# A change to a kernel

A Trainium2 kernel in raw Bass. Each change is traced through the code before it is run; then its result is given, and at the end why.

## The inputs

From the reference program:

~~~python
kernel_name = 'mk_xattn_ffn_d2_seqx_r8_7f602e'
~~~

The reference program's inputs, by name, type and shape:

~~~text
x: float32 [1, 1024, 128]
ctx_1024: float32 [1, 6404, 128]
mask_Bx1x1xS2_fk0: float32 [1, 1, 1, 6404]
L0_xattn_Wq: float32 [128, 128]
L0_xattn_bq: float32 [128]
L0_xattn_Wk: float32 [128, 128]
L0_xattn_bk: float32 [128]
L0_xattn_Wv: float32 [128, 128]
L0_xattn_bv: float32 [128]
L0_xattn_Wo: float32 [128, 128]
L0_xattn_bo: float32 [128]
L0_ffn_ws1: float32 [128, 128]
L0_ffn_bs1: float32 [128]
L0_ffn_ws2: float32 [128, 128]
L0_ffn_bs2: float32 [128]
L0_ffn_We1: float32 [31, 128, 128]
L0_ffn_Be1: float32 [31, 128]
L0_ffn_We2: float32 [31, 128, 128]
L0_ffn_Be2: float32 [31, 128]
L0_ffn_Wr: float32 [128, 31]
L0_ffn_br: float32 [31]
L1_xattn_w_sim: float32 [384]
L1_xattn_b_sim: float32 [1]
L1_xattn_W_qv: float32 [512, 128]
L1_xattn_b_qv: float32 [128]
L1_ffn_gate_w: float32 [128, 32]
L1_ffn_shared_gate_w: float32 [128, 256]
L1_ffn_shared_up_w: float32 [128, 256]
L1_ffn_shared_down_w: float32 [256, 128]
L1_ffn_routed_gate_w: float32 [32, 128, 256]
L1_ffn_routed_up_w: float32 [32, 128, 256]
L1_ffn_routed_down_w: float32 [32, 256, 128]
~~~

## The kernel

This version passes the check below. Parts that the changes do not touch are left out, as marked.

~~~python
from contextlib import ExitStack
import numpy as np
import concourse.bass as bass
from concourse import mybir
F32 = mybir.dt.float32
BF16 = mybir.dt.bfloat16
ALU = mybir.AluOpType
ACT = mybir.ActivationFunctionType
AX = mybir.AxisListType
P = 128
BANK = 512
TOKENS = 1024
DIM = 128
TT = TOKENS // P
KEYS = 6404
KT = -(-KEYS // P)
KEY_TAIL = KEYS - (KT - 1) * P
KPAD = KT * P
STEP_TILES = BANK // P
STEPS = -(-KT // STEP_TILES)
LAST_TILES = KT - (STEPS - 1) * STEP_TILES
HEADS = 16
DH = DIM // HEADS
GH = 4
GROUPS = HEADS // GH
STRIP = P // GH
SCALE = float(1.0 / np.sqrt(np.float32(DH)))
# ... lines 28 to 33 left out
HALF = TOKENS // 2
HT = HALF // P
UNITS = STEP_TILES * GH
LAST_UNITS = LAST_TILES * GH
PASS_UNITS = (STEPS - 1) * UNITS + LAST_UNITS
PROBS = 8
PV_LAG = 4
# ... lines 41 to 46 stand in the diff
    with engine.Fori(0, (STEPS - 3) // 2) as i:
        step(2 * i + 1, 1, STEP_TILES, i)
        step(2 * i + 2, 0, STEP_TILES, i + 1)
# ... lines 50 to 55 left out
def over_passes(engine, run):
    with engine.Fori(0, GROUPS - 1) as g:
# ... lines 58 to 63 left out
def build_program(nc, x, ctx_in, mask, wq, bq, wk, bk, wv, bv, wo, bo, ws1, bs1, ws2, bs2, we1, be1, we2, be2,
                  wr, br, w_sim, b_sim, w_qv, b_qv, gate_w, sh_gate, sh_up, sh_down, rt_gate, rt_up, rt_down, out):
    ctx = ExitStack()
    with ctx:
        def sb(name, shape, dt=F32):
            return ctx.enter_context(nc.sbuf_tensor(name, shape, dt))
        def sem(name):
            return ctx.enter_context(nc.semaphore(name))
        def dram(name, shape, dt):
            return nc.dram_tensor(name, shape, dt, kind="Internal").ap()
        experts0 = we1.shape[0]
        items0 = experts0 + 1
# ... lines 76 to 84 stand in the diff
        xn = sb("xn", [P, TT, DIM])
        xnT = sb("xnT", [P, TOKENS])
        turned = sb("turned", [P, TOKENS])
        c_nat = sb("c_nat", [P, KT, DIM])
        c_T = sb("c_T", [P, KPAD])
        v_nat = sb("v_nat", [P, KT, DIM])
        k_parts = sb("k_parts", [P, 3 * KPAD], BF16)
        sims = k_parts[:, 0:2 * KEYS].bitcast(F32)
        ke = [sb(f"ke{i}", [P, GH, BANK], BF16) for i in range(2)]
        km = [sb(f"km{i}", [P, GH, BANK], BF16) for i in range(2)]
        qe = [sb(f"qe{i}", [P, GH, HALF], BF16) for i in range(2)]
        qm = [sb(f"qm{i}", [P, GH, HALF], BF16) for i in range(2)]
        vs = [sb(f"vs{i}", [P, STEP_TILES, GH, STRIP]) for i in range(2)]
        probs = sb("probs", [P, PROBS, BANK])
# ... lines 99 to 101 left out
        zeros = sb("zeros", [P, BANK], BF16)
# ... lines 103 to 129 left out
        gates = sb("gates", [P, TT, 32])
        gatesT = acc_sb[0:32, :]
        gcol = sb("gcol", [P, 4, TT])
# ... lines 133 to 136 left out
        row_max = sb("row_max", [P, TT])
        ew = sb("ew", [P, P])
        w1s = ke[0][:, :, :].rearrange("p a b -> p (a b)").bitcast(F32)[:, 0:4 * P].rearrange("p (s n) -> p s n", s=4)
# ... lines 140 to 148 stand in the diff
        var_ready std_ready xn_ready turn_ready turn_copied
        ctxT_ready ctxT_copied k_ready k_read v_ready v_copied q_ready
        negmin_ready maskparts_ready kparts_ready qparts_ready mr_stored kst_mask qst_stored res_ready
        max_ready max_free negc_ready ct_ready cparts_ready run_maxed shift_chain den_ready at_ready o_ready
        weighed vs_free ke_free score_ready exp_done acc_copied vs_ready step_maxed
        qm_loaded qe_loaded crows_loaded ones_ready
        attn_ready x1_ready rl_ready lg_ready e_ready gates_ready gt_ready gt_copied b2_ready
# ... lines 156 to 162 stand in the diff
        kst_piece = [sem(f"kst_piece{i}") for i in range(len(PIECES))]
        kst_mask = sem("kst_mask_rows")
        kst_rest = sem("kst_rest")
        qe_loaded = [sem(f"qe_loaded{i}") for i in range(2)]
        qm_loaded = [sem(f"qm_loaded{i}") for i in range(2)]
        crows_loaded = [sem(f"crows_loaded{i}") for i in range(2)]
# ... lines 169 to 175 stand in the diff
        def col(v):
            return v.rearrange("(p a) -> p a", a=1)
        @block.sync
        def _(sp):
            sp.dma_start(x_nat[:, :, :], x[0].rearrange("(t p) d -> p t d", p=P)).then_inc(S["x_loaded"], 16)
            c_full = ctx_in[0, 0:(KT - 1) * P, :].rearrange("(t p) d -> p t d", p=P)
            for i in range(3):
                a, b = 16 * i, min(16 * i + 16, KT - 1)
                sp.dma_start(c_nat[:, a:b, :], c_full[:, a:b, :]).then_inc(ctx_loaded[i], 16)
            sp.dma_start(c_nat[:, 48:KT - 1, :], c_full[:, 48:KT - 1, :]).then_inc(ctx_loaded[3], 16)
            sp.wait_ge(S["tail_zeroed"], 1)
            sp.dma_start(c_nat[0:KEY_TAIL, KT - 1, :], ctx_in[0, (KT - 1) * P:KEYS, :]).then_inc(ctx_loaded[3], 16)
            loads = [(w_q[:, :], wq), (w_k[:, :], wk), (w_v[:, :], wv), (w_o[:, :], wo),
                     (cols[:, 0:1], col(bq)), (cols[:, 1:2], col(bk)), (bv_row[:, :], row(bv)), (bo_row[:, :], row(bo))]
            for dst, src in loads:
                sp.dma_start(dst, src).then_inc(S["w_loaded"], 16)
# ... lines 192 to 202 left out
            for dst, src in late:
                sp.dma_start(dst, src).then_inc(S["ffn_w_loaded"], 16)
# ... lines 205 to 208 left out
            for k in range(2):
                sp.dma_start(q_stack[:, ROW_MASK + 3 * k:ROW_MASK + 3 * k + 3, :],
                             const_rows[0:3 * HEADS, k * TOKENS:(k + 1) * TOKENS]).then_inc(S["qst_stored"], 16)
# ... lines 212 to 217 left out
            def store_keys(g, a, b, done):
                lo, hi = a * BANK, min(b * BANK, KPAD)
                for r, (part, _) in enumerate(PAIRS):
                    sp.dma_start(k_stack[g * GH:(g + 1) * GH, r * DH:(r + 1) * DH, lo:hi],
                                 k_parts[g * GH * DH:(g + 1) * GH * DH, part * KPAD + lo:part * KPAD + hi]).then_inc(done, 16)
# ... lines 223 to 236 left out
            def load_keys(dst, sems, g, s, slot, tiles):
# ... lines 238 to 257 left out
            def load_pass(g, half, more):
                N = 2 * g + half
                def step(s, slot, tiles, nth):
# ... lines 261 to 263 left out
                    sp.sem_inc(S["ke_free"], 1)
# ... lines 265 to 275 left out
                    load_qe(ng, nhalf)
                over_steps(sp, step)
# ... lines 278 to 283 stand in the diff
                for dst, src in sources:
                    sp.dma_start(dst, src).then_inc(wit_loaded[slot], 16)
            def routed(e, slot):
                load_item(e, slot, [
                    (w1s[:, slot, :], we1[bass.ds(e, 1), :, :].rearrange("a p n -> p (a n)")),
                    (w2s[:, slot, :], we2[bass.ds(e, 1), :, :].rearrange("a p n -> p (a n)")),
                    (b1s[:, slot:slot + 1], be1[bass.ds(e, 1), :].rearrange("a p -> p a"))])
            with sp.Fori(0, items0 // 4 - 1) as i:
                for k in range(4):
                    routed(4 * i + k, k)
# ... lines 294 to 314 stand in the diff
        def _(pool):
            pool.memset(ident[:, :], 0.0).then_inc(S["ident_done"], 1)
            pool.memset(c_nat[:, KT - 1, :], 0.0).then_inc(S["tail_zeroed"], 1)
            pool.memset(maskp[:, :], 3.0).then_inc(S["mask_padded"], 1)
            pool.wait_ge(S["ident_done"], 1)
            pool.affine_select(out=ident[:, :], in_=ident[:, :], compare_op=ALU.not_equal, fill=1.0, base=0,
                               pattern=[[-1, P]], channel_multiplier=1).then_inc(S["ident_done"], 1)
            pool.wait_ge(S["negmin_ready"], 1)
            pool.partition_all_reduce(small[:, 1:2], small[:, 0:1], P, bass.bass_isa.ReduceOp.max)\
# ... lines 324 to 327 left out
            pool.memset(zeros[:, :], 0.0)
            pool.memset(vs[0][:, :, :, :], 0.0)
            pool.memset(vs[1][:, :, :, :], 0.0).then_inc(S["slots_zeroed"], 1)
# ... lines 331 to 341 left out
            def stage(g, half, more):
                def step(s, slot, tiles, nth):
                    pool.wait_ge(S["weighed"], PASS_UNITS * (2 * g + half) + UNITS * before(s) + PROBS)
                    pool.sem_inc(S["vs_free"], 1)
                    src = v_nat[:, bass.ds(STEP_TILES * s, tiles), bass.ds(GH * DH * g, GH * DH)]
                    pool.tensor_copy(vs[slot][:, 0:tiles, :, 0:DH], src.rearrange("p t (h d) -> p t h d", d=DH))\
# ... lines 348 to 351 left out
            with pool.Fori(0, items0 // 4) as i:
                for k in range(4):
# ... lines 354 to 359 stand in the diff
                pool.tensor_copy(ew[:, :], turned[:, bass.ds(q * P, P)]).then_inc(S["ew_staged"], 1)
            with pool.Fori(0, TT) as q:
                stage_ew(q)
            pool.wait_ge(S["mrow_ready"], 1)
            pool.partition_all_reduce(small[:, 9:10], small[:, 8:9], P, bass.bass_isa.ReduceOp.max)\
                .then_inc(S["gmax_ready"], 1)
# ... lines 366 to 377 stand in the diff
            last.then_inc(S["turn_ready"], 1)
        @block.tensor
        def _(pe):
            pe.wait_ge(S["ident_done"], 2)
            def turn_ctx(s):
# ... lines 383 to 386 left out
                for k in range(key_tiles_of(s)):
                    last = pe.transpose(ps[:, s % 2, k * P:(k + 1) * P], c_nat[:, 4 * s + k, :], ident[:, :])
# ... lines 389 to 405 left out
            pe.wait_ge(S["turn_copied"], 2)
# ... lines 407 to 418 left out
            pe.sem_inc(S["weighed"], PROBS)
            pe.sem_inc(S["max_ready"], 1)
            def scores(U, u, slot, first, queries):
                t, h = u // GH, u % GH
                pe.wait_ge(S["exp_done"], U + u + (2 if slot == 0 and not first and u < 2 else 1))
# ... lines 424 to 438 left out
            def turn_shift(n):
                pe.wait_ge(S["negc_ready"], n + 1)
                pe.transpose(ps[0:GH * HT, 3, 0:P], neg_max[:, :], ident[:, :]).then_inc(S["ct_ready"], 1)
# ... lines 442 to 454 left out
            def run_pass(g, half, more):
# ... lines 456 to 468 left out
                def step(s, slot, tiles, nth):
                    units, U = tiles * GH, PASS_UNITS * N + UNITS * s
                    first, last = (isinstance(s, int) and s == k for k in (0, STEPS - 1))
# ... lines 472 to 506 left out
            pe.wait_ge(S["turn_copied"], 4)
# ... lines 508 to 513 left out
            pe.wait_ge(S["turn_copied"], 6)
# ... lines 515 to 529 left out
            pe.sem_inc(S["y_ready"], 8)
# ... lines 531 to 541 left out
            def item_weights(slot, turn_):
                pe.wait_ge(wit_loaded[slot], 48 * (turn_ + 1))
# ... lines 544 to 563 left out
            pe.wait_ge(S["turn_copied"], 8)
# ... lines 565 to 590 left out
            pe.sem_inc(S["sim_ready"], 1)
            pe.sem_inc(S["pt_ready"], 2)
            pe.sem_inc(S["hq_read"], 2)
# ... lines 594 to 615 left out
            pe.wait_ge(S["turn_copied"], 10)
            pe.wait_ge(S["wf_ready"], 2)
            for t in range(TT):
                cut = slice(t * P, (t + 1) * P)
                dst = ps[:, t // 4, (t % 4) * P:(t % 4 + 1) * P]
                pe.matmul(dst, xnT[:, cut], w_feat[:, 0, :], start=True, stop=False)
                pe.matmul(dst, turned[:, cut], w_feat[:, 1, :], start=False, stop=False)
                last = pe.matmul(dst, acc_sb[:, cut], w_feat[:, 2, :], start=False, stop=True)
            last.then_inc(S["f_ready"], 1)
            pe.wait_ge(S["xn_ready"], 4)
            turn(pe, xn, 6)
            pe.wait_ge(S["turn_copied"], 12)
            for t in range(TT):
# ... lines 629 to 675 stand in the diff
            def copy_turned(dst, bank):
                turns[0] += 1
                act.wait_ge(S["turn_ready"], turns[0])
                for half in range(2):
                    act.copy(dst[:, half * BANK:(half + 1) * BANK], ps[:, bank + half, :]).then_inc(S["turn_copied"], 1)
# ... lines 681 to 686 left out
            copy_turned(xnT, 6)
            for s in range(STEPS + 1):
                if s < STEPS:
                    w = key_tiles_of(s) * P
                    act.wait_ge(S["ctxT_ready"], s + 1)
                    act.copy(c_T[:, s * BANK:s * BANK + w], ps[:, s % 2, 0:w]).then_inc(S["ctxT_copied"], 1)
                if s:
# ... lines 694 to 702 left out
                    act.copy(v_nat[:, 4 * (s - 1):4 * (s - 1) + w // P, :],
                             ps[:, 4 + (s - 1) % 2, 0:w].rearrange("p (t n) -> p t n", n=DIM)).then_inc(S["v_copied"], 1)
            act.sem_inc(S["exp_done"], 3)
            act.wait_ge(S["qst_stored"], 16 * (len(PAIRS) + 2))
            def exp_pass(g, half, more):
                def step(s, slot, tiles, nth):
                    U = PASS_UNITS * (2 * g + half) + UNITS * s
                    first = isinstance(s, int) and s == 0
                    for u in range(tiles * GH):
                        act.wait_ge(S["score_ready"], U + u + 1)
                        act.wait_ge(S["weighed"], U + u + (1 + PROBS // 2 if first and u < PROBS // 2 else 1))
# ... lines 714 to 725 left out
            act.copy(gatesT[:, :], ps[0:32, 5:7, :].rearrange("p b n -> p (b n)")).then_inc(S["gt_copied"], 1)
            act.sem_inc(S["h_done"], 2)
# ... lines 728 to 741 left out
            def copy_sims(q, c):
                w = width(c)
                act.wait_ge(S["sim_ready"], STEPS * q + c + 2)
                act.copy(sims[:, c * BANK:c * BANK + w], ps[:, c % 2, 0:w]).then_inc(S["sim_copied"], 1)
            act.sem_inc(S["sim_copied"], 2)
# ... lines 747 to 758 left out
            with act.Fori(0, TT - 1) as q:
# ... lines 760 to 764 left out
            copy_turned(turned, 6)
            deviations()
            copy_turned(xnT, 6)
# ... lines 768 to 783 stand in the diff
            def link(ins):
                links[0] += 1
                ins.then_inc(S["chain"], 1)
                dve.wait_ge(S["chain"], links[0])
            norms = [0]
            def layernorm(src):
                norms[0] += 1
                for t in range(TT):
                    last = dve.bn_stats(stats[:, t, :], src[:, t, :])
                link(last)
                for t in range(TT):
                    last = dve.bn_aggr(mean_var[:, t, :], stats[:, t, :])
                link(last)
# ... lines 797 to 811 left out
            dve.memset(const_rows[:, TOKENS:2 * TOKENS], 0.0).then_inc(S["crow_done"], 1)
# ... lines 813 to 824 left out
            for half in range(2):
                dve.wait_ge(S["q_ready"], half + 1)
                cut = slice(half * BANK, (half + 1) * BANK)
# ... lines 828 to 833 left out
            for s in range(STEPS):
# ... lines 835 to 837 left out
                split(probs[:, s % 2, 0:w], probs[:, 5, 0:w], *parts).then_inc(S["kparts_ready"], 1)
                dve.wait_ge(S["kparts_ready"], s + 1)
            dve.sem_inc(S["max_free"], 2)
            dve.sem_inc(S["run_maxed"], 1)
            dve.sem_inc(S["o_ready"], 1)
            dve.sem_inc(S["acc_copied"], 1)
            def max_pass(n):
# ... lines 845 to 860 left out
                dve.tensor_scalar(neg_max[:, :], run_max[:, :], -1.0, None, ALU.mult).then_inc(S["negc_ready"], 1)
                dve.wait_ge(S["ct_ready"], n + 1)
                src = ps[0:GH * HT, 3, 0:P]
                hi, mid, lo = (shift_parts[:, a, :] for a in range(3))
                dve.tensor_copy(hi, src).then_inc(S["shift_chain"], 1)
                dve.wait_ge(S["shift_chain"], 3 * n + 1)
                dve.tensor_tensor(shift_f[:, :], src, hi, ALU.subtract).then_inc(S["shift_chain"], 1)
# ... lines 868 to 871 left out
            def normalise(g, half, n):
                dve.wait_ge(S["weighed"], PASS_UNITS * (n + 1) + PROBS)
                dve.tensor_copy(acc_sb[:, 0:HALF], ps[:, 7, :]).then_inc(S["acc_copied"], 1)
# ... lines 875 to 878 left out
                dve.tensor_tensor(xn[:, half * HT:(half + 1) * HT, bass.ds(GH * DH * g, GH * DH)]
                                  .rearrange("p t (h d) -> p t h d", d=DH), sums[:, :, :, 0:DH],
                                  rden[:, :, :].rearrange("p t (h a) -> p t h a", a=1).to_broadcast([P, HT, GH, DH]),
                                  ALU.mult).then_inc(S["o_ready"], 1)
# ... lines 883 to 907 left out
            dve.tensor_reduce(small[:, 24:32], lg[:, :, 0:E], AX.X, ALU.max, negate=True).then_inc(S["lg_ready"], 1)
# ... lines 909 to 919 left out
            dve.tensor_tensor(gates[:, :, 0:E], lg[:, :, 0:E], lg2[:, :, 0:E], ALU.subtract).then_inc(S["gates_ready"], 1)
            dve.wait_ge(S["b2_ready"], 1)
            link(dve.tensor_tensor(res[:, :, :], banks2(2), x_nat[:, :, :], ALU.add))
            dve.tensor_tensor(res[:, :, :], res[:, :, :], xn[:, :, :], ALU.add).then_inc(S["res1_ready"], 1)
            dve.wait_ge(S["res1_ready"], 1)
            dve.sem_inc(S["y_read"], 10)
            def add_items(i):
                for k in range(4):
                    dve.wait_ge(S["gcol_ready"], 4 * i + k + 1)
                    for half in range(2):
# ... lines 930 to 932 left out
                        for t in range(4):
                            tt = 4 * half + t
# ... lines 935 to 944 left out
            dve.wait_ge(S["turn_copied"], 8)
# ... lines 946 to 948 left out
            dve.sem_inc(S["pt_copied"], 2)
            dve.sem_inc(S["hq_ready"], 1)
# ... lines 951 to 957 left out
            def row_maximum(q):
                dve.wait_ge(S["cmax_ready"], STEPS * q + STEPS)
                dve.tensor_reduce(nmax1[:, 0:1], chunk_max[:, :], AX.X, ALU.max, negate=True).then_inc(S["nmax_ready"], 1)
                dve.wait_ge(S["nmax_ready"], q + 1)
                dve.tensor_copy(row_max[:, bass.ds(q, 1)], nmax1[:, 0:1]).then_inc(S["rmax_stored"], 1)
# ... lines 963 to 965 left out
            def co_tile(q, more):
# ... lines 967 to 979 left out
                dve.tensor_reduce(small[:, 4:5], dens[:, :], AX.X, ALU.add).then_inc(S["co_chain"], 1)
# ... lines 981 to 986 left out
                dve.tensor_scalar(res[:, bass.ds(q, 1), :].rearrange("p a n -> p (a n)"), ps[:, 4, 0:P], small[:, 5:6],
                                  None, ALU.mult).then_inc(S["hq_ready"], 1)
# ... lines 989 to 994 left out
            link(dve.tensor_tensor(row_max[:, :], rc, row_max[:, :], ALU.subtract))
            link(dve.tensor_scalar(row_max[:, :], row_max[:, :], bsim_row[:, 0:1], None, ALU.add))
            dve.tensor_reduce(small[:, 8:9], row_max[:, :], AX.X, ALU.max).then_inc(S["mrow_ready"], 1)
            dve.wait_ge(S["gmax_ready"], 1)
            dve.tensor_scalar(small[:, 12:13], small[:, 9:10], -1.0, None, ALU.mult).then_inc(S["gneg_ready"], 1)
            dve.wait_ge(S["bsum_ready"], 1)
            link(dve.reciprocal(small[:, 13:14], small[:, 11:12]))
            dve.tensor_scalar(small[:, 16:24], small[:, 16:24], small[:, 13:14], None, ALU.mult).then_inc(S["batt_ready"], 1)
            dve.wait_ge(S["hc_ready"], 1)
            link(dve.tensor_copy(small[:, 14:15], ps[:, 5, 64:65]))
            dve.scalar_tensor_tensor(out=w_feat[:, 0, :], in0=w_feat[:, 3, :], scalar=small[:, 14:15], in1=w_feat[:, 0, :],
                                     op0=ALU.mult, op1=ALU.add).then_inc(S["wf_ready"], 1)
            dve.wait_ge(S["turn_copied"], 10)
            dve.tensor_tensor(acc_sb[:, :], xnT[:, :], turned[:, :], ALU.mult).then_inc(S["wf_ready"], 1)
            dve.wait_ge(S["f_ready"], 1)
            link(dve.tensor_tensor(x_nat[:, :, :], banks2(0), x_nat[:, :, :], ALU.add))
            layernorm(x_nat)
            dve.wait_ge(S["lg1_ready"], 1)
            E1 = experts1
            for j in range(7):
                dve.memset(lg[:, :, E1 + j:E1 + j + 1], -1e30 * (j + 1))
                dve.memset(sel8[:, :, 1 + j:2 + j], -1e30 * (j + 1))
            link(dve.tensor_copy(lg[:, :, 0:E1], ps[:, 4, 0:TT * 32].rearrange("p (t e) -> p t e", e=32)))
            for t in range(TT):
                last = dve.max(top8[:, t, :], lg[:, t, 0:E1])
            link(last)
            dve.tensor_copy(sel8[:, :, 0:1], top8[:, :, 0:1]).then_inc(S["top1_ready"], 1)
            dve.wait_ge(S["top1_ready"], 1)
            for t in range(TT):
# ... lines 1024 to 1060 stand in the diff
        'L1_xattn_W_qv', 'L1_xattn_b_qv', 'L1_ffn_gate_w', 'L1_ffn_shared_gate_w', 'L1_ffn_shared_up_w',
        'L1_ffn_shared_down_w', 'L1_ffn_routed_gate_w', 'L1_ffn_routed_up_w', 'L1_ffn_routed_down_w']
_OUTS = [((1, 1024, 128), 'float32')]
# ... lines 1064 to 1080 left out
~~~

## The check

Each version is built for the chip and then run in the instruction-level simulator with its race detector on. The run must end, and the outputs must be finite and agree with the reference within bounds. A version can fail by a data race, a semaphore race, a deadlock, NaN or inf, wrong values, a read of memory that it has not written, or a refusal by the build. The simulator fills memory that was never written with NaN and refuses most reads of bytes that still belong to an earlier tile.

## Change 1, to the kernel above

~~~diff
--- before.py
+++ after.py
@@ -41,6 +41,7 @@
 SCORE_BANKS = 3
 PAIRS_STEP = GH * HT // 2
 PASS_PAIRS = STEPS * PAIRS_STEP
+RING = 8
 PIECES = [(0, 4), (4, 8), (8, 12), (12, 13)]
 def over_steps(engine, step):
     step(0, 0, STEP_TILES, 0)
@@ -76,9 +77,12 @@
         inter1 = sh_gate.shape[1]
         blocks1 = inter1 // P
         experts1 = rt_gate.shape[0]
+        tiles1 = -(-((TOKENS - experts1) // P + experts1) // RING) * RING
         k_stack = dram("k_stack", [HEADS, ROWS, KPAD], BF16)
         q_stack = dram("q_stack", [HEADS, ROWS, TOKENS], BF16)
         mask_rows = dram("mask_rows", [6, KPAD], BF16)
+        xs_sorted = dram("xs_sorted", [tiles1 * P, DIM], F32)
+        y_sorted = dram("y_sorted", [tiles1 * P, DIM], F32)
         ident = sb("ident", [P, P])
         x_nat = sb("x_nat", [P, TT, DIM])
         res = sb("res", [P, TT, DIM])
@@ -140,9 +144,35 @@
         w2s = ke[1][:, :, :].rearrange("p a b -> p (a b)").bitcast(F32)[:, 0:4 * P].rearrange("p (s n) -> p s n", s=4)
         hid = [probs[:, i, :] for i in range(2)]
         v_flat = v_nat[:, :, :].rearrange("p t n -> p (t n)")
-        wgs = v_flat[:, 0:4 * inter1].rearrange("p (s n) -> p s n", s=4)
-        wus = v_flat[:, 4 * inter1:8 * inter1].rearrange("p (s n) -> p s n", s=4)
-        wds = v_flat[:, 8 * inter1:12 * inter1].rearrange("p (s b n) -> p s b n", s=4, b=blocks1)
+        spare = k_parts[:, 2 * KPAD:3 * KPAD].bitcast(F32)
+        sh_gu = spare[:, 0:2 * inter1]
+        sh_d = spare[:, 2 * inter1:3 * inter1].rearrange("p (b n) -> p b n", b=blocks1)
+        xs_in = spare[:, 3 * inter1:3 * inter1 + RING * DIM].rearrange("p (s n) -> p s n", s=RING)
+        wgu = v_flat[:, 0:RING * 2 * inter1].rearrange("p (s n) -> p s n", s=RING)
+        wd = v_flat[:, RING * 2 * inter1:RING * 3 * inter1].rearrange("p (s b n) -> p s b n", s=RING, b=blocks1)
+        route0, route1 = (v[:, :, :, :].rearrange("p a b n -> p (a b n)") for v in vs)
+        tri = route0[:, 0:P]
+        ones = route0[:, P:2 * P]
+        fill_steps = route0[:, 2 * P:2 * P + TT]
+        tile_ids = route0[0:1, 3 * P:3 * P + tiles1]
+        tile_expert_f = route0[0:1, 3 * P + tiles1:3 * P + 2 * tiles1]
+        below = probs[:, 4:6, :].rearrange("p a n -> p (a n)")[:, 0:experts1 * experts1]\
+            .rearrange("p (e f) -> p e f", e=experts1)
+        pair_f = probs[:, 6:8, :].rearrange("p a n -> p (a n)")[:, 0:experts1 * experts1]\
+            .rearrange("p (e f) -> p e f", e=experts1)
+        tile_f = probs[:, 2:5, :].rearrange("p a n -> p (a n)")[0:1, 0:tiles1 * experts1]\
+            .rearrange("p (j e) -> p j e", j=tiles1)
+        counted = (TT + 1) * experts1
+        count = route1[:, 0:counted].rearrange("p (t e) -> p t e", e=experts1)
+        starts = route1[:, counted:counted + 4 * experts1]\
+            .rearrange("p (a e) -> p a e", e=experts1)
+        tile_expert = sb("tile_expert", [1, tiles1], mybir.dt.int32)
+        slot_f = sb("slot_f", [P, TT])
+        slot_of = sb("slot_of", [P, TT], mybir.dt.uint32)
+        xsT_t = [probs[:, 3, i * P:(i + 1) * P] for i in range(2)]
+        silu_t = [probs[:, 0, i * inter1:(i + 1) * inter1] for i in range(2)]
+        hid_t = [probs[:, 1, i * inter1:(i + 1) * inter1] for i in range(2)]
+        hidT_t = [probs[:, 2, i * inter1:(i + 1) * inter1] for i in range(2)]
         ps = ctx.enter_context(nc.psum_tensor("ps", [P, 8, BANK], F32))
         names = """ident_done tail_zeroed mask_padded minmask_done crow_done slots_zeroed
         x_loaded w_loaded mask_loaded ffn_w_loaded chain
@@ -156,7 +186,9 @@
         h_ready h_done y_ready y_read gcol_ready
         ew_ready ew_staged ew_free sim_ready sim_copied nmax_ready p_ready pt_ready pt_copied hq_ready hq_read
         rc_ready mrow_ready gmax_ready bexp_ready bsum_ready batt_ready hc_ready wf_ready f_ready x3_ready
-        lg1_ready sg_ready xs_ready gates1_ready gu_ready sg_done hd_ready y1_ready y1_read gcol1_ready
+        lg1_ready sg_ready xs_ready gates1_ready gu_ready sg_done hd_ready y1_ready y1_read
+        route_const xs_zeroed rank_ready slots_ready experts_ready scattered y_stored gathered
+        xt_ready xt_copied t_gu_ready t_sg_done t_hd_ready ht_ready ht_copied down_done y_copied sh_loaded
         res1_ready xn_attn out_stored cmax_ready rmax_stored co_chain gneg_ready top1_ready score1_ready""".split()
         S = {n: sem(n) for n in names}
         ctx_loaded = [sem(f"ctx_loaded{i}") for i in range(4)]
@@ -169,7 +201,7 @@
         ke_loaded = [sem(f"ke_loaded{i}") for i in range(2)]
         km_loaded = [sem(f"km_loaded{i}") for i in range(2)]
         wit_loaded = [sem(f"wit_loaded{i}") for i in range(4)]
-        wit1_loaded = [sem(f"wit1_loaded{i}") for i in range(4)]
+        tile_loaded = [sem(f"tile_loaded{i}") for i in range(RING)]
         block = ctx.enter_context(nc.Block())
         def row(v):
             return v.rearrange("(a n) -> a n", a=1).to_broadcast([P, v.shape[0]])
@@ -278,6 +310,9 @@
                 if more:
                     load_shift(ng, nhalf)
             over_passes(sp, load_pass)
+            zero_rows = zeros[:, 0:2 * DIM].bitcast(F32).rearrange("p (a n) -> p a n", a=1)
+            sp.dma_start(xs_sorted.rearrange("(j p) n -> p j n", p=P), zero_rows.to_broadcast([P, tiles1, DIM]))\
+              .then_inc(S["xs_zeroed"], 16)
             sp.wait_ge(S["attn_ready"], 1)
             def load_item(e, slot, sources):
                 sp.wait_ge(S["y_ready"], 2 * e + 2)
@@ -294,21 +329,33 @@
             for k in range(3):
                 routed(items0 - 4 + k, k)
             load_item(items0 - 1, 3, [(w1s[:, 3, :], ws1), (w2s[:, 3, :], ws2), (b1s[:, 3:4], col(bs1))])
+            for dst, src in [(sh_gu[:, 0:inter1], sh_gate), (sh_gu[:, inter1:2 * inter1], sh_up),
+                             (sh_d, sh_down.rearrange("(b p) n -> p b n", p=P))]:
+                sp.dma_start(dst, src).then_inc(S["sh_loaded"], 16)
             sp.wait_ge(S["f_ready"], 1)
-            def load_item1(e, slot, g_src, u_src, d_src):
-                sp.wait_ge(S["y1_ready"], 2 * e + 2)
-                sp.dma_start(wgs[:, slot, :], g_src).then_inc(wit1_loaded[slot], 16)
-                sp.dma_start(wus[:, slot, :], u_src).then_inc(wit1_loaded[slot], 16)
-                sp.dma_start(wds[:, slot, :, :], d_src).then_inc(wit1_loaded[slot], 16)
-            def routed1(e, slot):
-                load_item1(e + 1, slot, rt_gate[bass.ds(e, 1), :, :].rearrange("a p n -> p (a n)"),
-                           rt_up[bass.ds(e, 1), :, :].rearrange("a p n -> p (a n)"),
-                           rt_down[bass.ds(e, 1), :, :].rearrange("a (b p) n -> p (a b) n", p=P))
-            load_item1(0, 0, sh_gate, sh_up, sh_down.rearrange("(b p) n -> p b n", p=P))
-            with sp.Fori(0, experts1 // 4) as i:
-                for k in range(4):
-                    routed1(4 * i + k, (k + 1) % 4)
-            sp.wait_ge(S["y1_read"], 2 * (experts1 + 1) + 10)
+            sp.wait_ge(S["experts_ready"], 1)
+            sp.wait_ge(S["scattered"], 16 * TT)
+            def load_tile(j, slot):
+                e = nc.values_load(tile_expert[0:1, bass.ds(j, 1)], engines=(mybir.EngineType.SP,), min_val=0,
+                                   max_val=experts1 - 1)
+                sp.wait_ge(S["down_done"], j + 1)
+                for dst, src in [(xs_in[:, slot, :], xs_sorted[bass.ds(j * P, P), :]),
+                                 (wgu[:, slot, 0:inter1], rt_gate[bass.ds(e, 1), :, :].rearrange("a p n -> p (a n)")),
+                                 (wgu[:, slot, inter1:2 * inter1], rt_up[bass.ds(e, 1), :, :].rearrange("a p n -> p (a n)")),
+                                 (wd[:, slot, :, :], rt_down[bass.ds(e, 1), :, :].rearrange("a (b p) n -> p (a b) n", p=P))]:
+                    sp.dma_start(dst, src).then_inc(tile_loaded[slot], 16)
+            def store_ring(i):
+                sp.wait_ge(S["y_copied"], RING * i + RING + 2)
+                sp.dma_start(y_sorted[bass.ds(i * (RING * P), RING * P), :].rearrange("(k p) n -> p k n", p=P),
+                             c_nat[:, bass.ds(i * RING, RING), :]).then_inc(S["y_stored"], 16)
+            for k in range(RING):
+                load_tile(k, k)
+            with sp.Fori(0, tiles1 // RING - 1) as i:
+                for k in range(RING):
+                    load_tile(RING * i + RING + k, k)
+                store_ring(i)
+            store_ring(tiles1 // RING - 1)
+            sp.wait_ge(S["y1_read"], 2 + 10 + 2)
             sp.dma_start(out[0].rearrange("(t p) d -> p t d", p=P), x_nat[:, :, :]).then_inc(S["out_stored"], 16)
             sp.wait_ge(S["out_stored"], 16)
         @block.gpsimd
@@ -354,6 +401,17 @@
                     pool.wait_ge(S["y_read"], 2 * (4 * i + k) + 4)
                     pool.tensor_copy(gcol[:, k, :], gates[:, :, bass.ds(4 * i + k, 1)].rearrange("p t a -> p (t a)"))\
                         .then_inc(S["gcol_ready"], 1)
+            pool.memset(ones[:, :], 1.0)
+            pool.memset(tri[:, :], 1.0).then_inc(S["route_const"], 1)
+            pool.memset(below, 1.0).then_inc(S["route_const"], 1)
+            pool.iota(fill_steps[:, :], pattern=[[P, TT]], base=0, channel_multiplier=0, allow_small_or_imprecise_dtypes=True)
+            pool.iota(tile_ids[:, :], pattern=[[1, tiles1]], base=0, channel_multiplier=0,
+                      allow_small_or_imprecise_dtypes=True).then_inc(S["route_const"], 1)
+            pool.wait_ge(S["route_const"], 3)
+            pool.affine_select(out=tri[:, :], in_=tri[:, :], compare_op=ALU.is_gt, fill=0.0, base=0,
+                               pattern=[[1, P]], channel_multiplier=-1)
+            pool.affine_select(out=below, in_=below, compare_op=ALU.is_gt, fill=0.0, base=0,
+                               pattern=[[1, experts1], [-1, experts1]], channel_multiplier=0).then_inc(S["route_const"], 1)
             pool.wait_ge(S["ew_ready"], 1)
             def stage_ew(q):
                 pool.wait_ge(S["sim_ready"], STEPS * q + 1)
@@ -366,12 +424,17 @@
             pool.wait_ge(S["bexp_ready"], 1)
             pool.partition_all_reduce(small[:, 11:12], small[:, 10:11], P, bass.bass_isa.ReduceOp.add)\
                 .then_inc(S["bsum_ready"], 1)
-            pool.wait_ge(S["gates1_ready"], 1)
-            with pool.Fori(0, experts1 // 4) as i:
-                for k in range(4):
-                    pool.wait_ge(S["y1_read"], 2 * (4 * i + k) + 6)
-                    pool.tensor_copy(gcol[:, (k + 1) % 4, :], gates[:, :, bass.ds(4 * i + k, 1)].rearrange("p t a -> p (t a)"))\
-                        .then_inc(S["gcol1_ready"], 1)
+            pool.wait_ge(S["xs_zeroed"], 16)
+            pool.wait_ge(S["xs_ready"], 1)
+            pool.wait_ge(S["slots_ready"], 1)
+            for t in range(TT):
+                pool.indirect_dma_start(xs_sorted, bass.IndirectOffsetOnAxis(ap=slot_of[:, t:t + 1], axis=0),
+                                        res[:, t, :], None).then_inc(S["scattered"], 16)
+            pool.wait_ge(S["y_stored"], 16 * (tiles1 // RING))
+            for t in range(TT):
+                pool.indirect_dma_start(turned[:, t * P:(t + 1) * P], None, y_sorted,
+                                        bass.IndirectOffsetOnAxis(ap=slot_of[:, t:t + 1], axis=0))\
+                    .then_inc(S["gathered"], 16)
         def turn(pe, src, banks):
             for t in range(TT):
                 last = pe.transpose(ps[:, banks + t // 4, (t % 4) * P:(t % 4 + 1) * P], src[:, t, :], ident[:, :])
@@ -629,47 +692,76 @@
                 last = pe.matmul(ps[:, 4, t * 32:(t + 1) * 32], xnT[:, t * P:(t + 1) * P], w_gate1[:, :],
                                  start=True, stop=True)
             last.then_inc(S["lg1_ready"], 1)
-            pe.wait_ge(S["xs_ready"], 1)
-            turn(pe, res, 6)
-            pe.wait_ge(S["turn_copied"], 14)
-            def gate_up(n, half, blk, slot, tokens):
+            def gate_up(n, half, blk):
                 pe.wait_ge(S["hd_ready"], n + 1)
                 cut = slice(half * HALF, (half + 1) * HALF)
-                pe.matmul(ps[:, 2 * blk, :], wgs[:, slot, blk * P:(blk + 1) * P], tokens[:, cut], start=True, stop=True)
-                pe.matmul(ps[:, 2 * blk + 1, :], wus[:, slot, blk * P:(blk + 1) * P], tokens[:, cut], start=True, stop=True)\
-                  .then_inc(S["gu_ready"], 1)
-            def down(m, half, slot):
-                pe.wait_ge(S["hd_ready"], blocks1 * (m + 1) + 2)
-                pe.wait_ge(S["y1_read"], m + 9)
+                pe.matmul(ps[:, 2 * blk, :], sh_gu[:, blk * P:(blk + 1) * P], xnT[:, cut], start=True, stop=True)
+                pe.matmul(ps[:, 2 * blk + 1, :], sh_gu[:, inter1 + blk * P:inter1 + (blk + 1) * P], xnT[:, cut],
+                          start=True, stop=True).then_inc(S["gu_ready"], 1)
+            def down(half):
+                pe.wait_ge(S["hd_ready"], blocks1 * (half + 1) + 2)
                 for t in range(4):
                     for blk in range(blocks1):
                         last = pe.matmul(ps[:, 4 + half, t * P:(t + 1) * P], probs[:, 4 + 2 * half + blk, t * P:(t + 1) * P],
-                                         wds[:, slot, blk, :], start=(blk == 0), stop=(blk == blocks1 - 1))
+                                         sh_d[:, blk, :], start=(blk == 0), stop=(blk == blocks1 - 1))
                 last.then_inc(S["y1_ready"], 1)
-            def item1(e, slot, turn_, tokens, nxt):
-                for half in range(2):
-                    m = 2 * e + half
-                    if half == 0:
-                        gate_up(blocks1 * (m + 1), 1, 0, slot, tokens)
-                        gate_up(blocks1 * (m + 1) + 1, 1, 1, slot, tokens)
-                    elif nxt is not None:
-                        nslot, nturn = nxt
-                        pe.wait_ge(wit1_loaded[nslot], 48 * (nturn + 1))
-                        gate_up(blocks1 * (m + 1), 0, 0, nslot, turned)
-                        gate_up(blocks1 * (m + 1) + 1, 0, 1, nslot, turned)
-                    down(m, half, slot)
-            pe.sem_inc(S["y1_ready"], 8)
-            pe.wait_ge(wit1_loaded[0], 48)
-            for blk in range(blocks1):
-                gate_up(blk, 0, blk, 0, xnT)
-            item1(0, 0, 0, xnT, (1, 0))
-            with pe.Fori(0, experts1 // 4 - 1) as i:
-                for k in range(4):
-                    item1(4 * i + k + 1, (k + 1) % 4, i, turned, ((k + 2) % 4, i + (1 if k >= 2 else 0)))
-            last_i = experts1 // 4 - 1
-            for k in range(4):
-                item1(4 * last_i + k + 1, (k + 1) % 4, last_i, turned,
-                      ((k + 2) % 4, last_i + (1 if k >= 2 else 0)) if k < 3 else None)
+            pe.wait_ge(S["sh_loaded"], 48)
+            gate_up(0, 0, 0)
+            gate_up(1, 0, 1)
+            pe.wait_ge(S["route_const"], 4)
+            pe.wait_ge(S["gates1_ready"], 1)
+            pe.matmul(ps[:, 6, 0:TT * experts1], tri[:, :], gates[:, :, :].rearrange("p t e -> p (t e)"), start=True, stop=True)
+            pe.matmul(ps[:, 7, 0:TT * experts1], ones[:, :], gates[:, :, :].rearrange("p t e -> p (t e)"), start=True, stop=True)\
+              .then_inc(S["rank_ready"], 1)
+            gate_up(2, 1, 0)
+            gate_up(3, 1, 1)
+            down(0)
+            down(1)
+            def turn_tokens(j, slot, k, turn_):
+                pe.wait_ge(tile_loaded[slot], 64 * (turn_ + 1))
+                pe.wait_ge(S["xt_copied"], j + 1)
+                pe.transpose(ps[:, 6 + k % 2, 0:P], xs_in[:, slot, :], ident[:, :]).then_inc(S["xt_ready"], 1)
+            def tile_gate_up(j, slot, k):
+                pe.wait_ge(S["xt_copied"], j + 3)
+                pe.wait_ge(S["t_hd_ready"], j + 1)
+                pe.matmul(ps[:, k % 2, :], xsT_t[k % 2], wgu[:, slot, :], start=True, stop=True).then_inc(S["t_gu_ready"], 1)
+            def turn_hidden(j, k):
+                pe.wait_ge(S["t_hd_ready"], j + 3)
+                pe.wait_ge(S["ht_copied"], j + 1)
+                for blk in range(blocks1):
+                    last = pe.transpose(ps[:, 2 + k % 2, blk * P:(blk + 1) * P], hid_t[k % 2][:, blk * P:(blk + 1) * P],
+                                        ident[:, :])
+                last.then_inc(S["ht_ready"], 1)
+            def tile_down(j, slot, k):
+                pe.wait_ge(S["ht_copied"], j + 3)
+                pe.wait_ge(S["y_copied"], j + 1)
+                for blk in range(blocks1):
+                    last = pe.matmul(ps[:, 4 + k % 2, 0:P], hidT_t[k % 2][:, blk * P:(blk + 1) * P], wd[:, slot, blk, :],
+                                     start=(blk == 0), stop=(blk == blocks1 - 1))
+                last.then_inc(S["down_done"], 1)
+            def ring(i, first, last):
+                for k in range(RING):
+                    j = RING * i + k
+                    if not (last and k == RING - 1):
+                        tile_gate_up(j + 1, (k + 1) % RING, k + 1)
+                    if not (last and k >= RING - 2):
+                        turn_tokens(j + 2, (k + 2) % RING, k, i + (1 if k >= RING - 2 else 0))
+                    turn_hidden(j, k)
+                    if not (first and k == 0):
+                        tile_down(j - 1, (k - 1) % RING, k + 1)
+            pe.sem_inc(S["down_done"], RING)
+            pe.sem_inc(S["xt_ready"], 2)
+            pe.sem_inc(S["t_gu_ready"], 2)
+            pe.sem_inc(S["ht_ready"], 2)
+            pe.wait_ge(S["y1_read"], 2 + 10)
+            turn_tokens(0, 0, 0, 0)
+            turn_tokens(1, 1, 1, 0)
+            tile_gate_up(0, 0, 0)
+            ring(0, True, False)
+            with pe.Fori(1, tiles1 // RING - 1) as i:
+                ring(i, False, False)
+            ring(tiles1 // RING - 1, False, True)
+            tile_down(tiles1 - 1, RING - 1, 1)
         @block.scalar
         def _(act):
             turns = [0]
@@ -768,16 +860,32 @@
             act.wait_ge(S["top1_ready"], 1)
             act.activation(small[:, 48:56], top8[:, :, 0:1].rearrange("p t a -> p (t a)"), ACT.Sigmoid)\
                .then_inc(S["score1_ready"], 1)
-            copy_turned(turned, 6)
             act.sem_inc(S["sg_done"], 2)
-            def silus(n, blk):
+            for n in range(2 * blocks1):
+                blk = n % blocks1
                 act.wait_ge(S["gu_ready"], n + 1)
                 act.wait_ge(S["hd_ready"], n + 1)
                 act.activation(probs[:, blk, :], ps[:, 2 * blk, :], ACT.Silu).then_inc(S["sg_done"], 1)
-            with act.Fori(0, experts1 + 1) as e:
-                for half in range(2):
-                    for blk in range(blocks1):
-                        silus(2 * blocks1 * e + blocks1 * half + blk, blk)
+            act.sem_inc(S["xt_copied"], 2)
+            act.sem_inc(S["t_sg_done"], 2)
+            act.wait_ge(S["y1_read"], 2 + 10)
+            def copy_tokens(j, k):
+                act.wait_ge(S["xt_ready"], j + 3)
+                act.wait_ge(S["t_gu_ready"], j + 1)
+                act.copy(xsT_t[k % 2], ps[:, 6 + k % 2, 0:P]).then_inc(S["xt_copied"], 1)
+            def ring_values(i, last):
+                for k in range(RING):
+                    j = RING * i + k
+                    act.wait_ge(S["t_gu_ready"], j + 3)
+                    act.wait_ge(S["t_hd_ready"], j + 1)
+                    act.activation(silu_t[k % 2], ps[:, k % 2, 0:inter1], ACT.Silu).then_inc(S["t_sg_done"], 1)
+                    if not (last and k >= RING - 2):
+                        copy_tokens(j + 2, k)
+            copy_tokens(0, 0)
+            copy_tokens(1, 1)
+            with act.Fori(0, tiles1 // RING - 1) as i:
+                ring_values(i, False)
+            ring_values(tiles1 // RING - 1, True)
         @block.vector
         def _(dve):
             links = [0]
@@ -1024,37 +1132,79 @@
                 last = dve.match_replace(lg2[:, t, 0:E1 + 7], sel8[:, t, :], lg[:, t, 0:E1 + 7], 3e38)
             link(last)
             dve.tensor_scalar(gates[:, :, 0:E1], lg2[:, :, 0:E1], 3e38, None, ALU.is_equal).then_inc(S["gates1_ready"], 1)
-            dve.memset(gcol[:, 0, :], 1.0)
             dve.wait_ge(S["score1_ready"], 1)
             dve.tensor_tensor(res[:, :, :], xn[:, :, :],
                               small[:, 48:56].rearrange("p (t a) -> p t a", a=1).to_broadcast([P, TT, DIM]), ALU.mult)\
                .then_inc(S["xs_ready"], 1)
-            dve.wait_ge(S["xs_ready"], 1)
+            dve.wait_ge(S["rank_ready"], 1)
+            dve.wait_ge(S["route_const"], 4)
+            totals = ps[:, 7, 0:TT * E1].rearrange("p (t e) -> p t e", e=E1)
+            link(dve.memset(count[:, 0, :], 0.0))
+            for t in range(TT):
+                link(dve.tensor_tensor(count[:, t + 1, :], totals[:, t, :], count[:, t, :], ALU.add))
+            fills_of = pair_f[:, 0:TT, :].rearrange("p t e -> p (t e)").rearrange("p (e t) -> p e t", t=TT)
+            link(dve.tensor_tensor(fills_of, count[:, TT, :].rearrange("p (e a) -> p e a", a=1).to_broadcast([P, E1, TT]),
+                                   fill_steps[:, :].rearrange("p (a t) -> p a t", a=1).to_broadcast([P, E1, TT]), ALU.is_gt))
+            link(dve.tensor_reduce(starts[:, 0, :], fills_of, AX.X, ALU.add))
+            link(dve.tensor_tensor(pair_f, starts[:, 0:1, :].to_broadcast([P, E1, E1]), below, ALU.mult))
+            link(dve.tensor_reduce(starts[:, 1, :], pair_f, AX.X, ALU.add))
+            link(dve.tensor_scalar(starts[:, 3, :], starts[:, 1, :], float(P), None, ALU.mult))
+            place = pair_f[:, 0:TT, :]
+            link(dve.tensor_tensor(place, ps[:, 6, 0:TT * E1].rearrange("p (t e) -> p t e", e=E1), count[:, 0:TT, :], ALU.add))
+            link(dve.tensor_tensor(place, place, starts[:, 3:4, :].to_broadcast([P, TT, E1]), ALU.add))
+            link(dve.tensor_tensor(place, place, gates[:, :, :], ALU.mult))
+            link(dve.tensor_reduce(slot_f[:, :], place, AX.X, ALU.add))
+            dve.tensor_copy(slot_of[:, :], slot_f[:, :]).then_inc(S["slots_ready"], 1)
+            link(dve.tensor_tensor(starts[:, 2, :], starts[:, 1, :], starts[:, 0, :], ALU.add))
+            link(dve.tensor_tensor(tile_f, starts[0:1, 2:3, :].to_broadcast([1, tiles1, E1]),
+                                   tile_ids[:, :].rearrange("p (j a) -> p j a", a=1).to_broadcast([1, tiles1, E1]), ALU.is_le))
+            link(dve.tensor_reduce(tile_expert_f[:, :], tile_f, AX.X, ALU.add))
+            link(dve.tensor_scalar(tile_expert_f[:, :], tile_expert_f[:, :], float(E1 - 1), None, ALU.min))
+            dve.tensor_copy(tile_expert[:, :], tile_expert_f[:, :]).then_inc(S["experts_ready"], 1)
             dve.sem_inc(S["hd_ready"], 2)
             dve.sem_inc(S["y1_read"], 10)
-            def item1(e, slot):
-                for half in range(2):
-                    for blk in range(blocks1):
-                        n = 2 * blocks1 * e + blocks1 * half + blk
-                        dve.wait_ge(S["sg_done"], n + 3)
-                        dve.wait_ge(S["y1_ready"], 2 * e + half + 7)
-                        dve.tensor_tensor(probs[:, 4 + 2 * half + blk, :], probs[:, blk, :], ps[:, 2 * blk + 1, :], ALU.mult)\
-                           .then_inc(S["hd_ready"], 1)
-                for half in range(2):
-                    m = 2 * e + half
-                    dve.wait_ge(S["y1_ready"], m + 9)
-                    dve.wait_ge(S["y1_read"], m + 9)
-                    for t in range(4):
-                        tt = 4 * half + t
-                        last = dve.scalar_tensor_tensor(out=x_nat[:, tt, :], in0=ps[:, 4 + half, t * P:(t + 1) * P],
-                                                        scalar=gcol[:, slot, tt:tt + 1], in1=x_nat[:, tt, :],
-                                                        op0=ALU.mult, op1=ALU.add)
-                    last.then_inc(S["y1_read"], 1)
-            item1(0, 0)
-            with dve.Fori(0, experts1 // 4) as i:
-                for k in range(4):
-                    dve.wait_ge(S["gcol1_ready"], 4 * i + k + 1)
-                    item1(4 * i + k + 1, (k + 1) % 4)
+            for half in range(2):
+                for blk in range(blocks1):
+                    dve.wait_ge(S["sg_done"], blocks1 * half + blk + 3)
+                    dve.tensor_tensor(probs[:, 4 + 2 * half + blk, :], probs[:, blk, :], ps[:, 2 * blk + 1, :], ALU.mult)\
+                       .then_inc(S["hd_ready"], 1)
+            for half in range(2):
+                dve.wait_ge(S["y1_ready"], half + 1)
+                dve.tensor_tensor(x_nat[:, 4 * half:4 * half + 4, :], ps[:, 4 + half, :].rearrange("p (t n) -> p t n", n=DIM),
+                                  x_nat[:, 4 * half:4 * half + 4, :], ALU.add).then_inc(S["y1_read"], 1)
+            dve.sem_inc(S["t_hd_ready"], 2)
+            dve.sem_inc(S["ht_copied"], 2)
+            dve.sem_inc(S["y_copied"], 2)
+            def multiply(j, k):
+                dve.wait_ge(S["t_sg_done"], j + 3)
+                dve.wait_ge(S["ht_ready"], j + 1)
+                dve.tensor_tensor(hid_t[k % 2], silu_t[k % 2], ps[:, k % 2, inter1:2 * inter1], ALU.mult)\
+                   .then_inc(S["t_hd_ready"], 1)
+            def copy_hidden(j, k):
+                dve.wait_ge(S["ht_ready"], j + 3)
+                dve.wait_ge(S["down_done"], j - 1 + RING)
+                dve.tensor_copy(hidT_t[k % 2], ps[:, 2 + k % 2, 0:inter1]).then_inc(S["ht_copied"], 1)
+            def copy_outputs(j, k):
+                dve.wait_ge(S["down_done"], j + 1 + RING)
+                dve.tensor_copy(c_nat[:, bass.ds(j, 1), :].rearrange("p a n -> p (a n)"), ps[:, 4 + k % 2, 0:P])\
+                   .then_inc(S["y_copied"], 1)
+            def ring_steps(i, first):
+                for k in range(RING):
+                    j = RING * i + k
+                    multiply(j, k)
+                    copy_hidden(j, k)
+                    if not (first and k == 0):
+                        copy_outputs(j - 1, k + 1)
+            ring_steps(0, True)
+            with dve.Fori(1, tiles1 // RING) as i:
+                ring_steps(i, False)
+            copy_outputs(tiles1 - 1, 1)
+            dve.wait_ge(S["gathered"], 16 * TT)
+            for half in range(2):
+                cut = slice(4 * half, 4 * half + 4)
+                dve.wait_ge(S["y1_read"], 11 + half)
+                dve.tensor_tensor(x_nat[:, cut, :], turned[:, half * HALF:(half + 1) * HALF].rearrange("p (t n) -> p t n", n=DIM),
+                                  x_nat[:, cut, :], ALU.add).then_inc(S["y1_read"], 1)
 _INS = ['x', 'ctx_1024', 'mask_Bx1x1xS2_fk0', 'L0_xattn_Wq', 'L0_xattn_bq', 'L0_xattn_Wk', 'L0_xattn_bk', 'L0_xattn_Wv',
         'L0_xattn_bv', 'L0_xattn_Wo', 'L0_xattn_bo', 'L0_ffn_ws1', 'L0_ffn_bs1', 'L0_ffn_ws2', 'L0_ffn_bs2', 'L0_ffn_We1',
         'L0_ffn_Be1', 'L0_ffn_We2', 'L0_ffn_Be2', 'L0_ffn_Wr', 'L0_ffn_br', 'L1_xattn_w_sim', 'L1_xattn_b_sim',
~~~

### Trace

**Step 1. The diff, hunk by hunk.**
- Constants: `RING = 8`.
- Names: `tiles1`, DRAM `xs_sorted` and `y_sorted`.
- Views: shared weights and `xs_in` in the last third of `k_parts`. `wgu`, `wd` in `v_nat`. Routing constants in `vs[0]`, `count` and `starts` in `vs[1]`. `below`, `pair_f`, `tile_f` and the tile work buffers in `probs`. New small tensors `tile_expert`, `slot_f`, `slot_of`.
- Semaphores: `gcol1_ready` and `wit1_loaded` go. About twenty names and `tile_loaded[8]` arrive.
- SP: zeroing of `xs_sorted`, shared weights, `load_tile`, `store_ring`, a new last wait.
- Pool: routing constants, then scatter and gather by `slot_of`.
- PE: the turn of `res` goes. Shared `gate_up`/`down`, two ranking matmuls into banks 6 and 7, then a tile pipeline on banks 0 to 7.
- ACT: one `copy_turned` goes. Four shared SiLUs, then tile work.
- DVE: routing arithmetic, `slots_ready`, `experts_ready`, priming of `hd_ready`, shared expert, tile work, final add.

**Step 2. Sizes of the views.** `gates[:, :, :]` flattened has 8*32 = 256 columns and is matched to `TT * experts1`, so `experts1` is 32. `tiles1` is 992//128 + 32 = 39, rounded up to 40. The worst case of padded tiles is 39, so 40 hold it, and `c_nat` has 51. `probs` slots of 256 for a `silu_t` pair need `inter1` = 256, in keeping with `blocks1` = 2. `wgu` takes 8*512 = 4096 and `wd` 2048, in total 6144 of the 6528 floats of `v_nat`. `spare` has 6528/2 = 3264 floats and uses 768 + 1024 = 1792. `sims` ends at bf16 column 12808, below 13056. In `vs[0]`, 384 + 40 + 40 = 464 of 512. In `vs[1]`, 288 + 128 = 416. All fit.

**Step 3. Do the views overlap in use?** `tile_f` spans 1280 floats from `probs` slot 2, so it enters the first 256 floats of slot 4, where `below` lies. The last read of `below` is the `pair_f` product, linked before `tile_f` is written on the same engine. That overlap is harmless. Pool writes `below` into slots 4 and 5 before the layer-1 attention. Whether that attention uses these slots is in left-out lines, so this stays unknown.

**Step 4. Ranking arithmetic.** The select on `tri` keeps 1 where i - p > 0, so `tri[k, m]` is 1 for k < m. The matmul computes lhsT.T @ rhs, which gives the number of earlier tokens in the tile. `ones` gives totals per tile. `count[t]` is the running total of earlier tiles, and `count[TT]` the whole. `fills_of` counts steps 0, 128, ... below the count, hence the ceiling. `below` keeps e - f > 0, so `starts[1]` is the exclusive prefix of tiles. `is_le` against tile ids counts the experts that end at or before tile j, which is its expert, capped at 31. The values look right.

**Step 5. What gates the first shared matmuls on PE?** After `lg1_ready`, PE does `pe.wait_ge(S["sh_loaded"], 48)`. SP issues those three loads before its `f_ready` wait, so the count arrives.
Then comes `gate_up(0, 0, 0)`, whose first line is `pe.wait_ge(S["hd_ready"], n + 1)`, with n = 0: it needs 1. `gate_up(1, 0, 1)` needs 2. Only after both does PE reach the two ranking matmuls, the second of which carries `.then_inc(S["rank_ready"], 1)`.

**Step 6. Who raises `hd_ready` to 1?** The printed increments are all on DVE: `dve.sem_inc(S["hd_ready"], 2)` and the `.then_inc(S["hd_ready"], 1)` of the shared products. Both stand after the routing block. That block starts, after `xs_ready`, with `dve.wait_ge(S["rank_ready"], 1)`.
In real numbers, DVE stops at `rank_ready` = 0 and wants 1. PE stops at `hd_ready` = 0 and wants 1. The priming of 2 follows the DVE wait, and the `rank_ready` increment follows the PE wait. Each engine takes its own stream in order, and a semaphore wait holds back what follows it. The TensorE reorder window of the Trainium skill (its TensorE page) pulls only LDWEIGHTS ahead, with matmuls in program order, so it offers no way round.

**Step 7. Could another engine break the circle?** ACT does `sem_inc(sg_done, 2)`, then waits `gu_ready` 1, which PE has not given. It only waits on `hd_ready`. Pool waits for `slots_ready`, which DVE gives later in the blocked part. SP waits for `experts_ready`, likewise later. In the removed code, `dve.sem_inc(S["hd_ready"], 2)` came right after `xs_ready`, with no wait on a PE product between. Its numbers (n + 1 for gate-up, `blocks1 * (m + 1) + 2` for down) also assume that those 2 are the only priming. An extra early increment in left-out lines would have upset the passing version's counts, for instance `down` waiting 4 for two products. So the count is truly 0 here, and the circle holds.

**Step 8. Earlier obstacles?** The `xs_sorted` zero DMA reads `zeros`, memset by Pool. The `slots_zeroed` increment comes on a later memset, and where SP waits on it is not printed. SP issues this DMA only after `over_passes(sp, load_pass)`, so most of the attention steps have passed by then. `route_const` reaches 1, 2, 3, then 4 after the selects, and both waiters use 4. Only the last of the first two memsets increments, but Pool's later instructions carry the counts. The indirect DMAs are issued from Pool, the engine the skill gives for them. The new matmul outputs are 256 columns of one bank. `values_load` reads int32 after `experts_ready`. SBUF grows by three tiny tensors. No build objection shows.

**Step 9. The tile pipeline, briefly.** `load_tile(0)` wants `down_done` 1 and PE primes 8. `tile_gate_up(0)` wants `xt_copied` 3, which is the priming of 2 plus the first copy. `copy_outputs(0)` wants 9. `store_ring(0)` wants `y_copied` 10, which is 2 + 8. In `load_tile(8..15)` of ring 1, the most wanted is `down_done` 16, given by tile 7's down, and PE's needs for it are loads up to tile 8 only. These counts close, but the program does not get this far.

**Step 10. Weighing.** The PE/DVE circle over `hd_ready` and `rank_ready` is certain on every schedule. The possible clash of Pool's `below` with attention use of `probs` would come earlier, but rests on unseen lines. The forecast is a deadlock, with PE at `gate_up(0, 0, 0)` and DVE at `rank_ready`.

Verdict before the run: it deadlocks (chance of passing: 3 in 100).

### Result

The version deadlocked.

~~~text
DeadlockException: Deadlock detected!
simulate(): machine quiescent with 21 timeline(s) still parked — deadlock:
  Core 0: PE waits for DVE, DVE waits for PE.
  The program has branches, so an instruction said to be still to come may never run.
  Core 0: PE is stuck at I-5341 (Matmult, kernel.py:698): hd_ready (Sem194) is 0 and must be >= 1. DVE I-9368 (EventSemaphore, just before kernel.py:1169) would add 2, but comes 25 instructions after I-9321, where DVE is stuck; 4 more instructions would add to it.
  Core 0: DVE is stuck at I-9321 (EventSemaphore, just before kernel.py:1142): rank_ready (Sem199) is 0 and must be >= 1. PE I-5349 (Matmult, kernel.py:714) would add 1, but comes 6 instructions after I-5341, where PE is stuck.
  Core 0: SP is stuck at I-704 (EventSemaphore, just before kernel.py:339): experts_ready (Sem201) is 0 and must be >= 1. DVE I-9367 (TensorCopy, kernel.py:1163) would add 1, but comes 24 instructions after I-9321, where DVE is stuck.
  Core 0: PL is stuck at I-1535 (RegisterMove, just before kernel.py:431): slots_ready (Sem200) is 0 and must be >= 1. DVE I-9358 (TensorCopy, kernel.py:1157) would add 1, but comes 19 instructions after I-9321, where DVE is stuck.
  Co
~~~

## Trying a fix

Steps 5 and 6 found it: the message's PE stop (`hd_ready` 0, at kernel.py:698) and DVE stop (`rank_ready` 0, at kernel.py:1142) are that circle. The priming of 2, 25 instructions beyond the DVE stop, must precede the `rank_ready` wait.

~~~diff
--- before.py
+++ after.py
@@ -1137,4 +1137,5 @@
                               small[:, 48:56].rearrange("p (t a) -> p t a", a=1).to_broadcast([P, TT, DIM]), ALU.mult)\
                .then_inc(S["xs_ready"], 1)
+            dve.sem_inc(S["hd_ready"], 2)
             dve.wait_ge(S["rank_ready"], 1)
             dve.wait_ge(S["route_const"], 4)
@@ -1162,5 +1163,4 @@
             link(dve.tensor_scalar(tile_expert_f[:, :], tile_expert_f[:, :], float(E1 - 1), None, ALU.min))
             dve.tensor_copy(tile_expert[:, :], tile_expert_f[:, :]).then_inc(S["experts_ready"], 1)
-            dve.sem_inc(S["hd_ready"], 2)
             dve.sem_inc(S["y1_read"], 10)
             for half in range(2):
~~~

Two shared gate-ups may now run, then the ranking matmuls, so DVE gets `rank_ready`. The total stays 2 + 4. During routing ACT writes `probs` slots 0 and 1, while DVE works in slots 2 to 7, so nothing overlaps. The tile counts close. The remaining risk is the early `below` in slots 4 and 5, which left-out attention lines may overwrite, and the tile pipeline, not yet run. Passing is likelier than not. Chance of passing: 72 in 100.

The patched version passed the check.

The run confirms the circle and its cure: the check passes, including the tile pipeline; the patched version was not run on a chip. The move keeps the counts and gives up no part of the change.

The cause's "must precede the `rank_ready` wait" is too strong: the two ranking matmuls, with their waits, could instead go before `gate_up(0, 0, 0)`. The forecast's risk in `below` guessed at left-out lines; no fault showed.

## Why change 1 failed

The rule comes from the code: each engine runs its stream in order, and a wait holds back everything behind it. A priming that lets another engine start must not stand behind a wait for a product which that engine makes only after that start. Before the change no such wait stood in front of the priming of `hd_ready`; the waits for `f_ready` and `lg1_ready` do, but PE gives those before it needs `hd_ready`.

A chip would hang too (not run). The Trainium skill's page "Debugging Trainium Hangs" lists unsatisfiable semaphore waits as a cause.

The trace in hindsight. The forecast was right, by the real cause; steps 5 to 7 decided it.

False steps:
- Step 8: "The new matmul outputs are 256 columns of one bank". That holds for the two ranking matmuls. `tile_gate_up` and the shared `gate_up` write 512 columns, and the down products 128. Its "both waiters use 4" holds for PE and DVE; Pool waits on `route_const` too, for 3, before its selects.
- Step 9: "PE's needs for it are loads up to tile 8 only". Before `tile_down(7)`, PE runs `tile_gate_up(9)` and `turn_tokens(10)`, so tile 10 is needed. Its load wants `down_done` 11, given by tile 2's down, so the count still closes.

Steps 3 and 8 rested on left-out lines. The patched version keeps `below` in `probs` and the zeroing DMA unchanged, so the check found no fault in either, nor in the tile pipeline.

To carry over. When a cross-engine product and a wait for it are added, check that no increment, a priming included, that the producing engine needs before it can make the product stands behind the other engine's wait for that product.
